# A change to a kernel

A Trainium2 kernel in raw Bass. Each change is traced through the code before it is run; then its result is given, and at the end why.

## The inputs

The reference program's inputs, by name, type and shape:

~~~text
x: float32 [2, 1024, 256]
cond_256: float32 [2, 64]
mask_SxS_bk1: bool [1024, 1024]
L0_cond_rms_w: float32 [256]
L0_cond_wg_W: float32 [256, 8]
L0_cond_wg_b: float32 [8]
L0_cond_gg_W: float32 [64, 8]
L0_cond_gg_b: float32 [8]
L0_cond_W1: float32 [8, 256, 512]
L0_cond_b1: float32 [8, 512]
L0_cond_W2: float32 [8, 512, 512]
L0_cond_b2: float32 [8, 512]
L0_cond_W3: float32 [8, 512, 256]
L0_cond_b3: float32 [8, 256]
L0_attn_Wqkv: float32 [256, 768]
L0_attn_bqkv: float32 [768]
L0_attn_Wg: float32 [256, 682]
L0_attn_bg: float32 [682]
L0_attn_Wu: float32 [256, 682]
L0_attn_bu: float32 [682]
L0_attn_Wd: float32 [682, 256]
L0_attn_bd: float32 [256]
L0_attn_g1: float32 [256]
L0_attn_b1: float32 [256]
L0_attn_g2: float32 [256]
L0_attn_b2: float32 [256]
L0_cond2_Wq: float32 [256, 256]
L0_cond2_Wk: float32 [256, 256]
L0_cond2_Wv: float32 [256, 256]
L0_cond2_Wo: float32 [256, 256]
L0_cond2_rms_scale: float32 [256]
L0_cond2_Wc: float32 [512, 64]
L0_cond2_bc: float32 [512]
L0_ffn_gate_w: float32 [16, 256]
L0_ffn_w_gate: float32 [16, 256, 128]
L0_ffn_w_up: float32 [16, 256, 128]
L0_ffn_w_down: float32 [16, 128, 256]
L0_ffn_sw_gate: float32 [256, 128]
L0_ffn_sw_up: float32 [256, 128]
L0_ffn_sw_down: float32 [128, 256]
~~~

## The kernel

This version passes the check below. Parts that the changes do not touch are left out, as marked.

~~~python
from contextlib import ExitStack
import concourse.bass as bass
from concourse import mybir
ALU = mybir.AluOpType
ACT = mybir.ActivationFunctionType
F32 = mybir.dt.float32
F32R = mybir.dt.float32r
BF16 = mybir.dt.bfloat16
I32 = mybir.dt.int32
U32 = mybir.dt.uint32
U8 = mybir.dt.uint8
AX = mybir.AxisListType
P = 128
GT = 512
ET = 256
# ... lines 16 to 19 left out
        self.eng, self.sem, self.base, self.k = eng, sem, 0, 0
# ... lines 21 to 27 left out
def adaln_block(nc, d, out):
    T, D = d["x"].shape
    B = d["cond"].shape[0]
    S = T // B
    C = d["cond"].shape[1]
    NT, KC, G = T // P, D // P, T // GT
    TG = GT // P
    NB = NT // B
    E1, _, M1 = d["W1"].shape
# ... lines 37 to 47 left out
    with ExitStack() as ctx:
        def sem(name):
            return ctx.enter_context(nc.semaphore(name))
        def sb(name, shape, dt=F32):
            return ctx.enter_context(nc.sbuf_tensor(name, shape, dt))
# ... lines 53 to 55 left out
        act_hi = sb("act_hi", [P, KC, T], F32R)
        act_lo = sb("act_lo", [P, KC, T], F32R)
        actT = (act_hi, act_lo)
        y = sb("y", [P, NT, D])
        TILES = 2 * T // ET + 2 * (E1 - 2) + 2
        LONG = (TILES + T // ET) * ET
        x_rows = nc.dram_tensor("x_rows", [LONG, D], F32, kind="Internal").ap()
        y_rows = nc.dram_tensor("y_rows", [LONG, D], F32, kind="Internal").ap()
        top2 = sb("top2", [P, NT, 8])
        place = sb("place", [P, NT, 2], U32)
        tiles = sb("tiles", [P, 3, E1], I32)
        dve_chain = Chain(None, sem("dve_chain"))
        turned, hi_done, lo_done = sem("tr_turned"), sem("tr_hi"), sem("tr_lo")
        turns_done = [0]
        gate_sems = []
        x_tok = d["x"].rearrange("(i p) d -> p i d", p=P)
        def norm_rows(chain, act_req, act_ack, n_done, var_ap, tmp, eps, scale=1.0):
            chain.link(chain.eng.tensor_scalar(tmp, var_ap, scale, eps, ALU.mult, ALU.add))
            chain.eng.tensor_copy(tmp, tmp).then_inc(act_req, 1)
            chain.eng.wait_ge(act_ack, n_done)
            chain.link(chain.eng.reciprocal(tmp, tmp))
        def stage_gate1(load_weights):
            def sem(name):
# ... lines 79 to 84 stand in the diff
            filled, selected, ranked, placed, scattered = (sem(f"g1_{x}") for x in (
                "filled", "selected", "ranked", "placed", "scattered"))
            root_in, root, ein, eout = sem("g1_rootin"), sem("g1_root"), sem("g1_ein"), sem("g1_eout")
            with ExitStack() as st:
                def sbl(name, shape, dt=F32):
                    return st.enter_context(nc.sbuf_tensor(name, shape, dt))
                xT = sbl("g1_xTraw", [P, KC, T])
                xk = sbl("g1_xtok", [P, NT, D])
                junk = sbl("g1_junk", [P, D])
                lgT = sbl("g1_lgT", [E1, T])
                wg = sbl("g1_wg", [P, KC, E1])
                rw = sbl("g1_rw", [P, KC])
                wgh, wgl = sbl("g1_wgh", [P, KC, E1], F32R), sbl("g1_wgl", [P, KC, E1], F32R)
                bia, bib = sbl("g1_ba", [P, E1]), sbl("g1_bb", [P, E1])
                gg = sbl("g1_gg", [C, E1])
                cT, cTb = sbl("g1_cT", [C, B]), sbl("g1_cTb", [C, B, P])
# ... lines 101 to 110 left out
                thr, tri8 = sbl("g1_thr", [P, T // ET]), sbl("g1_tri8", [P, E1, E1])
                cmp_, nt, bt = sbl("g1_cmp", [P, E1, T // ET]), sbl("g1_nt", [P, E1]), sbl("g1_bt", [P, E1])
                pf = sbl("g1_pf", [P, NT, 2])
                ones, tri = sbl("g1_ones", [P, P], BF16), sbl("g1_tri", [P, P], BF16)
                zero = sbl("g1_zero", [P, D])
                block = st.enter_context(nc.Block())
                @block.sync
                def _(sp):
                    sp.dma_start(wg[:, :, :], d["wg_W"].rearrange("(k p) e -> p k e", p=P)).then_inc(w_in, 16)
                    sp.dma_start(rw[:, :], d["rms_w_cols"]).then_inc(w_in, 16)
                    sp.dma_start(bia[:, :], d["wg_b"].partition_broadcast(P)).then_inc(w_in, 16)
                    sp.dma_start(bib[:, :], d["gg_b"].partition_broadcast(P)).then_inc(w_in, 16)
                    sp.dma_start(gg[:, :], d["gg_W"]).then_inc(w_in, 16)
                    sp.dma_start(cT[:, :], d["condT"]).then_inc(w_in, 16)
                    for g in range(G):
                        sp.dma_start(xT[:, :, g * GT:(g + 1) * GT],
                                     d["xT"].rearrange("(k p) t -> p k t", p=P)[:, :, g * GT:(g + 1) * GT]).then_inc(loaded[g], 16)
                    sp.wait_ge(idn, 8)
                    rows = x_rows[0:TILES * ET, :].rearrange("(p n) d -> p n d", p=P)
                    part = TILES * ET // P // 4
                    for n in range(4):
# ... lines 132 to 137 stand in the diff
                    pool.wait_ge(idn, 1)
                    pool.affine_select(out=ident[:, :], in_=ident[:, :], compare_op=ALU.not_equal, fill=1.0,
                                       base=0, pattern=[[-1, P]], channel_multiplier=1).then_inc(idn, 1)
                    pool.iota(io[:, :], pattern=[[1, E1]], base=0, channel_multiplier=0,
                              allow_small_or_imprecise_dtypes=True).then_inc(idn, 1)
                    pool.iota(thr[:, :], pattern=[[ET, T // ET]], base=0, channel_multiplier=0,
                              allow_small_or_imprecise_dtypes=True).then_inc(idn, 1)
                    pool.memset(ones[:, :], 1.0).then_inc(idn, 1)
                    pool.memset(tri[:, :], 1.0).then_inc(idn, 1)
                    pool.memset(tri8[:, :, :], 1.0).then_inc(idn, 1)
                    pool.memset(zero[:, :], 0.0).then_inc(idn, 1)
                    pool.wait_ge(idn, 8)
                    pool.affine_select(out=tri[:, :], in_=tri[:, :], compare_op=ALU.is_gt, fill=0.0,
                                       base=0, pattern=[[1, P]], channel_multiplier=-1).then_inc(idn, 1)
                    pool.affine_select(out=tri8[:, :, :], in_=tri8[:, :, :], compare_op=ALU.is_gt, fill=0.0,
                                       base=0, pattern=[[1, E1], [-1, E1]], channel_multiplier=0).then_inc(idn, 1)
                    pool.wait_ge(filled, 16 * 4)
                    pool.wait_ge(placed, 1)
                    pool.wait_ge(tok_in, 16)
                    for i in range(NT):
                        for n in range(2):
                            pool.indirect_dma_start(
# ... lines 160 to 165 stand in the diff
                    act.wait_ge(tok_in, 16)
                    for i in range(NT):
                        if i:
                            act.wait_ge(sq, i)
                        act.activation(junk[:, :], xk[:, i, :], ACT.Square,
                                       accum_out=ss[:, i:i + 1]).then_inc(sq, 1)
                    for g in range(G):
                        act.wait_ge(flat, g + 1)
                        act.activation(lgT[:, g * GT:(g + 1) * GT], ps[3 + g][0:E1, :], ACT.Copy).then_inc(flat_out, 1)
                    act.wait_ge(root_in, 1)
                    act.activation(r[:, :], r[:, :], ACT.Sqrt).then_inc(root, 1)
                    act.wait_ge(ein, 1)
                    act.activation(w8[:, :, :], z[:, :, :], ACT.Exp).then_inc(eout, 1)
                @block.vector
                def _(dve):
                    ch = dve_chain.on(dve)
                    dve.wait_ge(w_in, 96)
# ... lines 183 to 186 left out
                    dve.tensor_copy(cTb[:, :, :], cT[:, :].unsqueeze(2).to_broadcast([C, B, P])).then_inc(wready, 1)
# ... lines 188 to 197 left out
                    ch.link(dve.tensor_tensor(bb[:, :, :], ps[1][:, 0:B * E1].rearrange("p (b e) -> p b e", b=B),
                                              bia[:, :].unsqueeze(1).to_broadcast([P, B, E1]), ALU.add))
                    dve.wait_ge(logit, 1)
                    ch.link(dve.tensor_tensor(z[:, :, :], ps[0][:, 0:NT * E1].rearrange("p (i e) -> p i e", i=NT),
                                              r[:, :].unsqueeze(2).to_broadcast([P, NT, E1]), ALU.mult))
                    for b in range(B):
                        ch.link(dve.tensor_tensor(z[:, b * NB:(b + 1) * NB, :], z[:, b * NB:(b + 1) * NB, :],
                                                  bb[:, b, :].unsqueeze(1).to_broadcast([P, NB, E1]), ALU.add))
                    ch.link(dve.tensor_reduce(mx[:, :], z[:, :, :], AX.X, ALU.max))
                    dve.tensor_tensor(z[:, :, :], z[:, :, :], mx[:, :].unsqueeze(2).to_broadcast([P, NT, E1]),
# ... lines 208 to 211 left out
                    ch.link(dve.tensor_tensor(w8[:, :, :], w8[:, :, :],
                                              sm[:, :].unsqueeze(2).to_broadcast([P, NT, E1]), ALU.mult))
# ... lines 214 to 222 left out
                    for n in range(2):
                        ch.link(dve.tensor_tensor(oh[n][:, :, :], io[:, :].unsqueeze(1).to_broadcast([P, NT, E1]),
# ... lines 225 to 230 left out
                    ch.link(dve.tensor_tensor(cmp_[:, :, :], cnt[:, :].unsqueeze(2).to_broadcast([P, E1, T // ET]),
                                              thr[:, :].unsqueeze(1).to_broadcast([P, E1, T // ET]), ALU.is_gt))
                    ch.link(dve.tensor_reduce(nt[:, :], cmp_[:, :, :], AX.X, ALU.add))
                    ch.link(dve.tensor_scalar(nt[:, :], nt[:, :], 2.0, None, ALU.max))
                    ch.link(dve.tensor_tensor(tri8[:, :, :], tri8[:, :, :],
                                              nt[:, :].unsqueeze(1).to_broadcast([P, E1, E1]), ALU.mult))
                    ch.link(dve.tensor_reduce(bt[:, :], tri8[:, :, :], AX.X, ALU.add))
                    ch.link(dve.tensor_copy(tiles[:, 0, :], nt[:, :]))
                    ch.link(dve.tensor_copy(tiles[:, 1, :], bt[:, :]))
                    ch.link(dve.tensor_reduce(sm[:, 0:1], nt[:, :], AX.X, ALU.add))
                    ch.link(dve.tensor_scalar(tiles[:, 2, 0:1], sm[:, 0:1], -1.0, float(LONG // ET - 1),
                                              ALU.mult, ALU.add))
                    ch.link(dve.tensor_scalar(bt[:, :], bt[:, :], float(ET), float(ET), ALU.mult, ALU.add))
                    ch.link(dve.tensor_tensor(pos[:, :, :], ps[2][:, 0:NT * E1].rearrange("p (i e) -> p i e", i=NT),
                                              bt[:, :].unsqueeze(1).to_broadcast([P, NT, E1]), ALU.add))
# ... lines 246 to 248 left out
                    dve.tensor_copy(place[:, :, :], pf[:, :, :]).then_inc(placed, 1)
# ... lines 250 to 272 left out
                    for k in range(1, NT):
                        pe.matmul(ps[2][:, k * E1:NT * E1], ones[:, :],
                                  sel[:, 0:NT - k, :].rearrange("p i e -> p (i e)"), start=False, stop=k == NT - 1)
                    pe.matmul(ps[2][:, NT * E1:(NT + 1) * E1], ones[:, :], selsum[:, :],
                              start=False, stop=True, skip_group_check=True).then_inc(ranked, 1)
        O2, O3 = KC * M1, KC * M1 + MC * M1
        NW = O3 + MC * D
        PARTS = ((0, O2, KC), (O2, O3, MC), (O3, NW, MC))
        def expert1_loader(raw, rawb, rawb3, win):
            def load_weights(sp, e):
                for n, (name, (o, o_end, c)) in enumerate(zip(("W1", "W2", "W3"), PARTS)):
                    src = d[name].rearrange("e (c p) n -> p e c n", p=P)[:, bass.ds(e, 1), :, :]
                    sp.dma_start(raw[:, o:o_end].rearrange("p (a c n) -> p a c n", a=1, c=c), src).then_inc(win[n], 16)
                    if n == 0:
                        for m in range(2):
                            sp.dma_start(rawb[:, m:m + 1, :], d[f"b{m + 1}_cols"][:, bass.ds(e, 1), :]).then_inc(win[n], 16)
                    if n == 2:
                        sp.dma_start(rawb3[:, :], d["b3"].rearrange("e d -> (e d)")[bass.ds(e * D, D)]
                                     .partition_broadcast(P)).then_inc(win[n], 16)
            return load_weights
        def stage_experts1(raw, rawb, rawb3, win, load_weights):
            wsp, wch = sem("e1_wsplit"), sem("e1_dve")
# ... lines 295 to 301 stand in the diff
            assert TT * D == GT and 2 * ET == GT and KC * ET == GT
            with ExitStack() as st:
                def sbl(name, shape, dt=F32):
                    return st.enter_context(nc.sbuf_tensor(name, shape, dt))
                w = [[sbl(f"e1_w{p}{h}", [P, NW], F32R) for h in "hl"] for p in range(2)]
                h1 = [sbl(f"e1_h1{h}", [P, MC, ET], F32R) for h in "hl"]
# ... lines 308 to 314 stand in the diff
                def experts(eng, between, step):
                    def turn(t, last):
                        for par in range(2):
                            e = bass.ds(2 * t + par, 1)
                            count = eng.value_load(tiles[0:1, 0, e], min_val=2, max_val=T // ET)
                            first = eng.value_load(tiles[0:1, 1, e], min_val=0, max_val=TILES - 3)
                            step(first, par, 1 - par, (t, par, last))
                            between(t, par, last)
                            with eng.Fori(1, count) as i:
                                step(first + i, par, par, None)
                    with eng.Fori(0, E1 // 2 - 1) as t:
                        turn(t, False)
                    turn(E1 // 2 - 1, True)
                    count = eng.value_load(tiles[0:1, 0, E1 - 1:E1], min_val=2, max_val=T // ET)
                    first = eng.value_load(tiles[0:1, 1, E1 - 1:E1], min_val=0, max_val=TILES - 3)
                    return first + count
                def load_rows(eng, n):
                    eng.dma_start(tile4(xg), rows(x_rows, n)).then_inc(xin, 16)
                rows = lambda v, n: v.rearrange("(n j p) d -> p n j d", p=P, j=TT)[:, bass.ds(n, 1), :, :]
                tile4 = lambda v: v[:, :, :].unsqueeze(1)
                @block.sync
                def _(sp):
                    def store_rows(n):
                        sp.wait_ge(o_add, n + 2)
                        sp.dma_start(rows(y_rows, n), tile4(yo)).then_inc(stored, 16)
                    def step(n, par, par3, _):
                        store_rows(n)
                    def between(t, par, last):
# ... lines 343 to 345 left out
                        sp.wait_ge(wsp, 3 * (e + 2))
                        load_weights(sp, e + 2)
                    sp.wait_ge(wsp, 3)
                    load_weights(sp, 1)
# ... lines 350 to 352 left out
                def _(pe):
                    def turn_rows(n):
                        pe.wait_ge(xin, (n + 1) * 16)
                        for k in range(KC):
                            for j in range(TT):
                                last = pe.transpose(ps[5][:, k * ET + j * P:k * ET + (j + 1) * P],
                                                    xg[:, j, k * P:(k + 1) * P], ident[:, :])
                        last.then_inc(xturned, 1)
                    def hidden(wt, o, kc, src, n, half):
                        for m in range(MC):
# ... lines 363 to 365 left out
                            bank = ps[c // 2][:, (c % 2) * ET:(c % 2 + 1) * ET]
                            for k in range(kc):
                                if half and m == 0 and k % 2 == 0:
                                    pe.wait_ge(h_s, (n + 1) * CP + k // 2 + 1)
                                for i, (a, b) in enumerate(PASSES):
                                    last = pe.matmul(bank, wt[a][:, o + k * M1 + m * P:o + k * M1 + (m + 1) * P],
                                                     src[b][:, k, :], start=k + i == 0, stop=k == kc - 1 and i == 2)
                            last.then_inc(h_ps, 1)
                    def layer3(wt, n):
                        pe.wait_ge(h_s, (n + 1) * CP)
                        pe.wait_ge(o_add, n + 1)
                        for j in range(TT):
                            for i, (k, (a, b)) in enumerate((k, p) for k in range(MC) for p in PASSES):
                                last = pe.matmul(ps[4][:, j * D:(j + 1) * D], h2[a][:, k, j * P:(j + 1) * P],
                                                 wt[b][:, O3 + k * D:O3 + (k + 1) * D],
                                                 start=i == 0, stop=i == 3 * MC - 1)
# ... lines 382 to 392 stand in the diff
                    n = experts(pe, lambda *_: None, step)
                    layer3(w[1], n)
                @block.scalar
                def _(act):
                    act.nop().then_inc(evac, CH)
                    def rows_hi(n):
                        act.wait_ge(xturned, n + 1)
                        act.activation(xs[0][:, :, :], ps[5][:, :].rearrange("p (k t) -> p k t", k=KC),
# ... lines 401 to 407 stand in the diff
                                rows_hi(n + 1)
                            if c % 2 == 0:
                                act.wait_ge(h_ps, n * CH + c + 2)
                                act.wait_ge(h_s, n * CP + c // 2 + 1)
                            act.activation(u[:, c // 2, c % 2, :], ps[c // 2][:, (c % 2) * ET:(c % 2 + 1) * ET],
                                           ACT.Relu, bias=bias[:, par, c // MC, c % MC:c % MC + 1]).then_inc(evac, 1)
                    load_rows(act, 1)
                    rows_hi(0)
                    experts(act, lambda *_: None, step)
                @block.gpsimd
                def _(pool):
                    for v in (h2[0][:, :, :], h2[1][:, :, :], w[1][0][:, O3:NW], w[1][1][:, O3:NW]):
# ... lines 420 to 431 stand in the diff
                            k = 2 * (c % (CP // 2))
                            pool.wait_ge(h_hi, n * CP + c + 1)
# ... lines 434 to 441 stand in the diff
                    ch = Chain(dve, wch)
                    dve.nop().then_inc(o_add, 1)
                    dve.nop().then_inc(stored, 16)
                    def split_weights(par, e, n):
                        o, o_end, _ = PARTS[n]
                        dve.wait_ge(win[n], (e + 1) * (48, 16, 32)[n])
                        if n == 0:
                            ch.link(dve.tensor_copy(bias[:, par, :, :], rawb[:, :, :]))
                        if n == 2:
                            ch.link(dve.tensor_copy(bias3[:, par, :], rawb3[:, :]))
                        ch.link(dve.tensor_copy(w[par][0][:, o:o_end], raw[:, o:o_end]))
                        dve.tensor_tensor(w[par][1][:, o:o_end], raw[:, o:o_end], w[par][0][:, o:o_end],
                                          ALU.subtract).then_inc(wsp, 1)
                    def rows_lo(n):
                        dve.wait_ge(xhi, n + 1)
                        dve.tensor_tensor(xs[1][:, :, :], ps[5][:, :].rearrange("p (k t) -> p k t", k=KC),
                                          xs[0][:, :, :], ALU.subtract).then_inc(xsp, 1)
# ... lines 459 to 463 left out
                    def output(n, par3):
                        dve.wait_ge(o_ps, n + 1)
                        dve.wait_ge(stored, (n + 1) * 16)
                        dve.tensor_tensor(yo[:, :, :], ps[4][:, :].rearrange("p (j d) -> p j d", j=TT),
                                          bias3[:, par3, :].unsqueeze(1).to_broadcast([P, TT, D]),
                                          ALU.add).then_inc(o_add, 1)
                    def step(n, par, par3, at):
                        def next_weights(part):
                            if at is not None and not (at[2] and at[1]):
                                if part == 0:
                                    ch.base, ch.k = before + (2 * at[0] + at[1]) * 5, 0
                                split_weights(1 - par, 2 * at[0] + at[1] + 1, part)
                        for c in range(CP // 2):
                            hi(n, c)
                        next_weights(0)
                        output(n, par3)
                        rows_lo(n + 1)
                        next_weights(1)
# ... lines 482 to 491 stand in the diff
        def weights_split(dve, ch, pairs, done):
            for raw, hi, lo in pairs:
                ch.link(dve.tensor_copy(hi, raw))
                dve.tensor_tensor(lo, raw, hi, ALU.subtract).then_inc(done, 1)
        def norm_root(chain, req, var_ap, tmp, eps, scale=1.0):
            chain.eng.tensor_scalar(tmp, var_ap, scale, eps, ALU.mult, ALU.add).then_inc(req, 1)
        def stage_linear_attention(qp, ff_raw, ff_in):
            gathered = [sem(f"la_in{g}") for g in range(G)]
            w_in, wsp, ones, gin = sem("la_win"), sem("la_wsplit"), sem("la_ones"), sem("la_gin")
            half, summed = sem("la_half"), sem("la_summed")
            qps, qact, qsum, qhi = sem("la_qps"), sem("la_qact"), sem("la_qsum"), sem("la_qhi")
            kps, kt, ke, ksum, khi = sem("la_kps"), sem("la_kt"), sem("la_ke"), sem("la_ksum"), sem("la_khi")
            qlo, klo = [sem(f"la_qlo{n}") for n in range(2)], [sem(f"la_klo{n}") for n in range(2)]
            kvps, kvdone, nps, nuse = sem("la_kvps"), sem("la_kvdone"), sem("la_nps"), sem("la_nuse")
            rreq, root, normed, densum = sem("la_rreq"), sem("la_root"), sem("la_normed"), sem("la_densum")
            n0 = turns_done[0]
            turns_done[0] += 2 * KC * G
            with ExitStack() as st:
                def sbl(name, shape, dt=F32):
                    return st.enter_context(nc.sbuf_tensor(name, shape, dt))
                two = sbl("la_two", [P, NT, 2, D])
                raw = sbl("la_raw", [P, KC, 3 * D])
# ... lines 514 to 558 left out
                def _(sp):
                    sp.dma_start(raw[:, :, :], d["Wqkv"].rearrange("(k p) n -> p k n", p=P)).then_inc(w_in, 16)
# ... lines 561 to 567 left out
                def _(pe):
# ... lines 569 to 601 left out
                    def keys_values(i):
                        low_parts(pe, klo, i, NT)
                        b, first, fin = i // NB, i % NB == 0, i % NB == NB - 1
                        if i == 0:
                            pe.wait_ge(ones, 6)
                        if b and first:
                            pe.wait_ge(kvdone, b)
                        for c in range(KC):
                            for n, (p_, q_) in enumerate(PASSES):
                                last = pe.matmul(ps[5 + c][:, 0:LW], kt_s[i % 2][p_][:, c * P:(c + 1) * P],
                                                 kt_s[i % 2][q_][:, D:D + LW], start=first and n == 0,
# ... lines 613 to 624 left out
                    pe.wait_ge(wsp, 1)
# ... lines 626 to 695 left out
                def _(pool):
# ... lines 697 to 702 left out
                    for i in range(NT):
                        for n in range(2):
                            pool.indirect_dma_start(
                                out=two[:, i, n, :], out_offset=None, in_=y_rows,
                                in_offset=bass.IndirectOffsetOnAxis(ap=place[:, i, n:n + 1], axis=0))\
# ... lines 708 to 714 left out
                def _(dve):
# ... lines 716 to 783 left out
                    weights_split(dve, ch, [(raw[:, :, :], w[0][:, :, :], w[1][:, :, :])], wsp)
# ... lines 785 to 821 left out
        def group_rows(row):
            return row.unsqueeze(1).to_broadcast([P, TG, D])
# ... lines 824 to 836 left out
        def stage_feed_forward(raw, raw_in):
            d_in, wsp, gin, bin_, padded = (sem(f"ff_{x}") for x in ("din", "wsplit", "gin", "bin", "padded"))
# ... lines 839 to 843 left out
            with ExitStack() as st:
                def sbl(name, shape, dt=F32):
                    return st.enter_context(nc.sbuf_tensor(name, shape, dt))
# ... lines 847 to 872 left out
                def _(pe):
                    def up(s):
                        g, m = s // FC, s % FC
                        for v, (wt, bank) in enumerate(((wg, ps[s % 2]), (wu, ps[2 + s % 2]))):
                            if s == 0:
                                pe.wait_ge(wsp, v + 1)
# ... lines 879 to 885 left out
                    def down(g):
                        if g == 0:
                            pe.wait_ge(wsp, 3)
# ... lines 889 to 961 left out
                def _(dve):
# ... lines 963 to 967 left out
                    for n, wt in enumerate((wg, wu)):
                        dve.wait_ge(raw_in[n], 16)
                        weights_split(dve, ch, [(raw[n][:, :, :], wt[0][:, :, 0:F], wt[1][:, :, 0:F])], wsp)
# ... lines 971 to 1006 left out
                    for s in range(NS):
# ... lines 1008 to 1010 left out
                        if s == 0:
                            dve.wait_ge(d_in, 32)
                            weights_split(dve, ch, [(rawd[:, :, :], wd[0][:, :, :], wd[1][:, :, :])], wsp)
# ... lines 1014 to 1027 left out
        def stage_project(kT, v_tok, n_live, live_at, mbias, pen, identb):
            w_in, wsp = sem("pj_win"), sem("pj_wsplit")
            qps, qhi, qlo, vps, vev = (sem(f"pj_{x}") for x in ("qps", "qhi", "qlo", "vps", "vev"))
            m_in, cnt_in, cnt_ps, mready, cset = (sem(f"pj_{x}") for x in ("min", "cntin", "cntps", "mready", "cset"))
            with ExitStack() as st:
                def sbl(name, shape, dt=F32):
                    return st.enter_context(nc.sbuf_tensor(name, shape, dt))
                raw = sbl("pj_raw", [P, 3, KC, D])
# ... lines 1036 to 1045 left out
                def _(sp):
                    for n, name in enumerate(("WqT", "WkT", "WvT")):
                        sp.dma_start(raw[:, n, :, :], d[name].rearrange("(k p) n -> p k n", p=P)).then_inc(w_in, 16)
# ... lines 1049 to 1055 left out
                def _(pe):
                    u = 0
                    for n in range(2):
                        pe.wait_ge(wsp, n + 1)
# ... lines 1060 to 1069 left out
                    pe.wait_ge(wsp, 3)
# ... lines 1071 to 1091 left out
                def _(dve):
                    ch = dve_chain.on(dve)
                    for n in range(3):
                        dve.wait_ge(w_in, 48)
                        weights_split(dve, ch, [(raw[:, n, :, :], w[0][:, n, :, :], w[1][:, n, :, :])], wsp)
# ... lines 1097 to 1127 left out
        def stage_attention(kT, v_tok, n_live, live_at, mbias, pen, identb, load_ahead):
# ... lines 1129 to 1132 left out
            with ExitStack() as st:
                def sbl(name, shape, dt=F32):
                    return st.enter_context(nc.sbuf_tensor(name, shape, dt))
                hm = sbl("at_hm", [P, HC])
                ones = sbl("at_ones", [P, HC])
                assert KC * T == B * KC * HC * P
# ... lines 1139 to 1150 left out
                NSTEP = QT * KC
# ... lines 1152 to 1156 left out
                at = lambda s: (s // NSTEP, (s % NSTEP) // KC, s % KC)
                hs = lambda c: slice(c * HC, (c + 1) * HC)
                def key_tile(eng, part, b, c, jt):
                    return eng.tensor_tensor(
                        kb[part][:, b, c, :, :],
                        kT[part][:, c, bass.ds(b * S + jt * P, P)].unsqueeze(1).to_broadcast([P, HC, P]),
                        hm[:, :].unsqueeze(2).to_broadcast([P, HC, P]), ALU.mult)
# ... lines 1164 to 1167 left out
                def _(pe):
                    n = nc.tensor.value_load(n_live[0:1, 0:1], min_val=1, max_val=QT)
                    pe.nop().then_inc(ptps, 2)
                    def scores(j, s):
                        b, u, c = at(s)
# ... lines 1173 to 1180 left out
                        for h2 in range(HC // HB):
# ... lines 1182 to 1185 left out
                            last = pe.matmul(bank[:, :], identb[:, :],
                                             mb[:, u, :].unsqueeze(1).to_broadcast([P, HB, P]),
# ... lines 1188 to 1196 left out
                    def values(j, s):
                        b, u, c = at(s)
# ... lines 1199 to 1206 left out
                    with pe.Fori(0, n) as j:
# ... lines 1208 to 1217 left out
                def _(act):
                    n = nc.scalar.value_load(n_live[0:1, 0:1], min_val=1, max_val=QT)
# ... lines 1220 to 1225 left out
                    with act.Fori(0, n) as j:
# ... lines 1227 to 1233 left out
                def _(pool):
                    n = nc.gpsimd.value_load(n_live[0:1, 0:1], min_val=1, max_val=QT)
# ... lines 1236 to 1249 left out
                    def scale(j, s):
                        b, u, c = at(s)
# ... lines 1252 to 1254 left out
                        pool.tensor_tensor(acc[:, b, u, hs(c), :], acc[:, b, u, hs(c), :],
                                           pn[:, s % 2, NP:NP + HC].unsqueeze(2).to_broadcast([P, HC, HD + 1]),
                                           ALU.mult).then_inc(scaled, 1)
                    def factor(j, s):
                        b, u, c = at(s)
# ... lines 1260 to 1268 left out
                    with pool.Fori(0, n) as j:
                        jt = nc.gpsimd.value_load(live_at[0:1, bass.ds(j, 1)], min_val=0, max_val=QT - 1)
# ... lines 1271 to 1273 left out
                        pool.tensor_copy(vb[:, :, :, 0:HD], v_tok[:, :, :].rearrange("p (b q) (h e) -> p b q h e", b=B, e=HD)
                                         [:, :, bass.ds(jt, 1), :, :].rearrange("p b q h e -> p (b q) h e")).then_inc(vb_set, 1)
# ... lines 1276 to 1284 left out
                def _(dve):
                    n = nc.vector.value_load(n_live[0:1, 0:1], min_val=1, max_val=QT)
# ... lines 1287 to 1289 left out
                    LAG = 4
                    def add(j, s):
                        b, u, c = at(s)
# ... lines 1293 to 1298 left out
                    with dve.Fori(0, n) as j:
                        jt = nc.vector.value_load(live_at[0:1, bass.ds(j, 1)], min_val=0, max_val=QT - 1)
# ... lines 1301 to 1303 left out
                        dve.tensor_copy(mb[:, :, :], mbias[:, :, bass.ds(jt * P, P)]).then_inc(mb_set, 1)
                        for s in range(NS):
                            b, u, c = at(s)
# ... lines 1307 to 1319 left out
                            dve.tensor_tensor(pn[:, s % 2, 0:NP].rearrange("p (h t) -> p h t", t=P), scr(s),
                                              mn[:, s % 2, :].unsqueeze(2).to_broadcast([P, HC, P]),
# ... lines 1322 to 1327 left out
                    for b in range(B):
                        last = dve.tensor_tensor(rc[:, b * QT:(b + 1) * QT, :], rc[:, b * QT:(b + 1) * QT, :],
                                                 pen[:, :].unsqueeze(2).to_broadcast([P, QT, NH]), ALU.add)
                    last.then_inc(fin, 1)
                    dve.wait_ge(fin, 2)
                    for i in range(B * QT):
                        dve.tensor_tensor(v_tok[:, i, :].rearrange("p (h e) -> p h e", e=HD),
                                          acc[:, i // QT, i % QT, :, 0:HD],
                                          rc[:, i, :].unsqueeze(2).to_broadcast([P, NH, HD]), ALU.mult)
        def stage_condition(xc, comb, pre, loaded, e2_raw, e2_w, e2_in, e2_split):
            raw, wc, cT, bc, rs, gw = pre
            names = ("sil", "csb", "mod", "wsp", "ops", "copied", "sq", "rreq", "root", "normed", "sq2",
                     "rturned", "rhi", "rlo", "gsq", "groot", "gnormed", "gps", "gsp", "lps", "zin", "zout", "root2", "flat", "flatout")
            (sil, csb, modp, wsp, ops, copied, sq, rreq, root, normed, sq2,
# ... lines 1342 to 1344 left out
            with ExitStack() as st:
                def sbl(name, shape, dt=F32):
                    return st.enter_context(nc.sbuf_tensor(name, shape, dt))
# ... lines 1348 to 1351 left out
                lgT = sbl("cd_lgT", [E2, T])
# ... lines 1353 to 1359 left out
                def _(pe):
# ... lines 1361 to 1398 left out
                    pe.wait_ge(wsp, 1)
# ... lines 1400 to 1456 left out
                def _(dve):
                    ch = dve_chain.on(dve)
                    bc3 = lambda v: v.unsqueeze(2).to_broadcast([P, NT, E2])
# ... lines 1460 to 1476 left out
                    dve.tensor_copy(cb[:, :, :], cT[:, :].unsqueeze(2).to_broadcast([C, B, P])).then_inc(csb, 1)
                    weights_split(dve, ch, [(raw[:, :, :], w[0][:, :, :], w[1][:, :, :])], wsp)
# ... lines 1479 to 1534 left out
        def load_expert2(sp, raw, win, e, slot):
            for name, o, c, n in (("w_gate", 0, KC, H2), ("w_up", OU, KC, H2), ("w_down", OD, 1, D)):
                src = d[name].rearrange("e (c p) n -> p e c n", p=P)[:, bass.ds(e, 1), :, :]
                sp.dma_start(raw[:, slot, o:o + c * n].rearrange("p (a c n) -> p a c n", a=1, c=c),
                             src).then_inc(win[slot], 16)
        def stage_experts2(comb, raw, w, win, wsp):
            names = ("dve", "hps", "sil", "h32", "hhi", "hsp", "ops", "used", "out")
            dch, hps, sil, h32d, hhi, hsp, ops, used, stored = (sem(f"e2_{x}") for x in names)
            LAG = 2
# ... lines 1544 to 1546 left out
            with ExitStack() as st:
                def sbl(name, shape, dt=F32):
                    return st.enter_context(nc.sbuf_tensor(name, shape, dt))
# ... lines 1550 to 1553 left out
                def _(sp):
                    with sp.Fori(1, E2 // 2) as t:
                        for slot in range(2):
                            sp.wait_ge(wsp, 2 * t - 1 + slot)
                            load_expert2(sp, raw, win, 2 * t + slot, slot)
                    sp.wait_ge(wsp, E2 - 1)
                    for name, o, c, n in (("sw_gate", 0, KC, H2), ("sw_up", OU, KC, H2), ("sw_down", OD, 1, D)):
                        sp.dma_start(raw[:, 0, o:o + c * n].rearrange("p (c n) -> p c n", c=c),
                                     d[name].rearrange("(c p) n -> p c n", p=P)).then_inc(win[0], 16)
# ... lines 1563 to 1568 left out
                def _(pe):
                    def up(s, step, e):
                        par, g = (s // G) % 2, s % G
                        if g == 0:
                            pe.wait_ge(wsp, e + 1)
# ... lines 1574 to 1591 left out
                    with pe.Fori(0, E2 // 2) as t:
# ... lines 1593 to 1599 left out
                def hidden_steps(eng, body):
                    for s in range(LAG):
                        body(s, s, None, 0, False)
                    with eng.Fori(0, E2 // 2 - 1) as t:
# ... lines 1604 to 1610 left out
                def _(act):
                    act.nop().then_inc(sil, 2)
                    def body(s, step, *_):
                        if s is None:
# ... lines 1615 to 1620 left out
                def _(pool):
                    def body(s, step, *_):
                        if s is None:
# ... lines 1624 to 1629 left out
                def _(dve):
                    dve.nop().then_inc(h32d, 2)
                    dve.nop().then_inc(used, 4)
                    def split(par, loads, ch):
                        dve.wait_ge(win[par], 48 * loads)
                        ch.link(dve.tensor_copy(w[par][0][:, :], raw[:, par, :]))
                        dve.tensor_tensor(w[par][1][:, :], raw[:, par, :], w[par][0][:, :], ALU.subtract).then_inc(wsp, 1)
                    chains = [Chain(dve, dch), Chain(dve, sem("e2_dve2"))]
                    def body(s, step, out_s, t, last_turn):
                        if s is not None:
                            dve.wait_ge(sil, step + 3)
                            dve.wait_ge(hps, 2 * step + 2)
                            if out_s is not None:
# ... lines 1643 to 1647 left out
                        if out_s is not None:
                            g = out_s % G
                            first = (step - LAG) * TG
                            for j in range(TG):
                                i = g * TG + j
                                dve.wait_ge(ops, first + j + 1)
                                dve.wait_ge(used, first + 1)
                                dve.scalar_tensor_tensor(out=y[:, i, :], in0=ps[4 + j][:, 0:D],
                                                         scalar=comb[:, i, bass.ds(2 * t + out_s // G, 1)],
                                                         in1=y[:, i, :], op0=ALU.mult, op1=ALU.add).then_inc(used, 1)
                            if g == G - 1 and s is not None:
                                par = out_s // G
                                if not (last_turn and par):
                                    chains[par].base, chains[par].k = t, 0
                                    split(par, t + 2, chains[par])
                    hidden_steps(dve, body)
        with ExitStack() as st:
            raw1 = [st.enter_context(nc.sbuf_tensor(f"e1_raw{n}", shape, F32))
                    for n, shape in (("", [P, NW]), ("b", [P, 2, MC]), ("b3", [P, D]))]
            win1 = [sem(f"e1_win{n}") for n in range(3)]
            load_weights = expert1_loader(*raw1, win1)
            stage_gate1(load_weights)
            stage_experts1(*raw1, win1, load_weights)
        qp = [sb(f"qp{h}", [P, KC, T], F32R) for h in "hl"]
        with ExitStack() as st:
            ff_raw = [st.enter_context(nc.sbuf_tensor(f"ff_raw{n}", [P, KC, F], F32)) for n in range(2)]
            ff_in = [sem(f"ff_in{n}") for n in range(2)]
            stage_linear_attention(qp, ff_raw, ff_in)
            stage_feed_forward(ff_raw, ff_in)
        v_tok = sb("v_tok", [P, NT, D])
        pre = (sb("cd_raw", [P, KC, D]), sb("cd_wc", [C, 2 * D]), sb("cd_cT", [C, B]), sb("cd_bc", [P, 2 * D]),
               sb("cd_rs", [P, D]), sb("cd_gw", [E2, D]))
        e2_raw = sb("e2_raw", [P, 2, NW2])
        pre_in, e2_in, e2_split = sem("cd_loaded"), [sem(f"e2_in{n}") for n in range(2)], sem("e2_split")
        def load_ahead(sp):
            raw, wc, cT, bc, rs, gw = pre
            sp.dma_start(cT[:, :], d["condT"]).then_inc(pre_in, 16)
            sp.dma_start(gw[:, :], d["gate_w"]).then_inc(pre_in, 16)
            sp.dma_start(raw[:, :, :], d["WoT"].rearrange("(k p) n -> p k n", p=P)).then_inc(pre_in, 16)
            sp.dma_start(wc[:, :], d["WcT"]).then_inc(pre_in, 16)
            sp.dma_start(bc[:, :], d["bc"].partition_broadcast(P)).then_inc(pre_in, 16)
            sp.dma_start(rs[:, :], d["rms_scale"].partition_broadcast(P)).then_inc(pre_in, 16)
            for slot in range(2):
                load_expert2(sp, e2_raw, e2_in, slot, slot)
        with ExitStack() as st:
            def sbm(name, shape, dt=F32):
                return st.enter_context(nc.sbuf_tensor(name, shape, dt))
            kT = [sbm(f"kT{h}", [P, KC, T], F32R) for h in "hl"]
# ... lines 1696 to 1704 left out
def kernel(**inputs):
# ... lines 1706 to 1711 left out
    arrays = {
        "x": x.reshape(-1, x.shape[-1]), "xT": x.reshape(-1, x.shape[-1]).T,
        "cond": a["cond_256"], "condT": a["cond_256"].T, "mask": a["mask_SxS_bk1"].view(np.int32),
# ... lines 1715 to 1719 left out
        "WqT": a["L0_cond2_Wq"].T, "WkT": a["L0_cond2_Wk"].T, "WvT": a["L0_cond2_Wv"].T,
        "WoT": a["L0_cond2_Wo"].T, "rms_scale": a["L0_cond2_rms_scale"], "WcT": a["L0_cond2_Wc"].T,
# ... lines 1722 to 1730 left out
    def cols(v):
        return v[:v.size // P * P].reshape(-1, P).T
# ... lines 1733 to 1742 left out
~~~

## The check

Each version is built for the chip and then run in the instruction-level simulator with its race detector on. The run must end, and the outputs must be finite and agree with the reference within bounds. A version can fail by a data race, a semaphore race, a deadlock, NaN or inf, wrong values, a read of memory that it has not written, or a refusal by the build. The simulator fills memory that was never written with NaN and refuses most reads of bytes that still belong to an earlier tile.

## Change 1, to the kernel above

~~~diff
--- before.py
+++ after.py
@@ -79,6 +79,7 @@
                 gate_sems.append(nc.alloc_semaphore(name=name))
                 return gate_sems[-1]
             loaded, tok_in, w_in = [sem(f"g1_xT{g}") for g in range(G)], sem("g1_x"), sem("g1_w")
+            unused = sem("g1_unused")
             idn, flat, flat_out = sem("g1_ident"), sem("g1_flat"), sem("g1_flatout")
             wready, asplit = sem("g1_wready"), sem("g1_split")
             sq, logit, cbias = sem("g1_sq"), sem("g1_logit"), sem("g1_cbias")
@@ -132,6 +133,13 @@
                         sp.dma_start(rows[:, n * part:(n + 1) * part, :],
                                      zero[:, :].unsqueeze(1).to_broadcast([P, part, D])).then_inc(filled, 16)
                     load_weights(sp, 0)
+                    sp.wait_ge(placed, 1)
+                    count = sp.value_load(tiles[0:1, 0, E1 - 1:E1], min_val=2, max_val=T // ET)
+                    first = sp.value_load(tiles[0:1, 1, E1 - 1:E1], min_val=0, max_val=TILES - 3)
+                    with sp.Fori(first + count + 1, LONG // ET) as n:
+                        for j in range(ET // P):
+                            sp.dma_start(y_rows.rearrange("(n j p) d -> p n j d", p=P, j=ET // P)[:, bass.ds(n, 1), j, :],
+                                         zero[:, :].unsqueeze(1)).then_inc(unused, 16)
                 @block.gpsimd
                 def _(pool):
                     pool.memset(ident[:, :], 0.0).then_inc(idn, 1)
@@ -160,6 +168,8 @@
                                 out=x_rows, out_offset=bass.IndirectOffsetOnAxis(ap=place[:, i, n:n + 1], axis=0),
                                 in_=xk[:, i, :], in_offset=None).then_inc(scattered, 16)
                     pool.wait_ge(scattered, 16 * 2 * NT)
+                    left = pool.value_load(tiles[0:1, 2, 0:1], min_val=1, max_val=LONG // ET)
+                    pool.wait_ge(unused, left * (16 * ET // P))
                 @block.scalar
                 def _(act):
                     act.dma_start(xk[:, :, :], x_tok).then_inc(tok_in, 16)
@@ -295,7 +305,6 @@
             xin, xturned, xhi, xsp = sem("e1_xin"), sem("e1_xturned"), sem("e1_xhi"), sem("e1_xsplit")
             h_ps, evac, h_hi, h_s = sem("e1_hps"), sem("e1_evac"), sem("e1_hhi"), sem("e1_hsplit")
             o_ps, o_add, stored, zeroed = sem("e1_ops"), sem("e1_oadd"), sem("e1_stored"), sem("e1_zeroed")
-            unused = sem("e1_unused")
             CH = 2 * MC
             CP = CH // 2
             TT = ET // P
@@ -308,7 +317,7 @@
                 h2 = [sbl(f"e1_h2{h}", [P, MC, ET], F32R) for h in "hl"]
                 u = sbl("e1_u", [P, CP, 2, ET])
                 xg, xs = sbl("e1_xg", [P, TT, D]), [sbl(f"e1_xs{h}", [P, KC, ET], F32R) for h in "hl"]
-                yo, nobody = sbl("e1_yo", [P, TT, D]), sbl("e1_nobody", [P, TT, D])
+                yo = sbl("e1_yo", [P, TT, D])
                 bias, bias3 = sbl("e1_bias", [P, 2, 2, MC]), sbl("e1_bias3", [P, 2, D])
                 nc.clear_and_free_semaphores(gate_sems)
                 block = st.enter_context(nc.Block())
@@ -382,11 +391,13 @@
                         last.then_inc(o_ps, 1)
                     def step(n, par, par3, at):
                         if at is not None:
-                            pe.wait_ge(wsp, (2 * at[0] + at[1] + 1) * 3)
+                            pe.wait_ge(wsp, (2 * at[0] + at[1]) * 3 + 1)
                         pe.wait_ge(xsp, n + 1)
                         hidden(w[par], 0, KC, xs, n, 0)
                         layer3(w[par3], n)
                         turn_rows(n + 1)
+                        if at is not None:
+                            pe.wait_ge(wsp, (2 * at[0] + at[1]) * 3 + 3)
                         hidden(w[par], O2, MC, h1, n, 1)
                     turn_rows(0)
                     pe.wait_ge(zeroed, 5)
@@ -401,7 +412,7 @@
                                        ACT.Copy).then_inc(xhi, 1)
                     def step(n, par, par3, at):
                         if at is not None:
-                            act.wait_ge(wsp, (2 * at[0] + at[1] + 1) * 3)
+                            act.wait_ge(wsp, (2 * at[0] + at[1]) * 3 + 1)
                         load_rows(act, n + 2)
                         for c in range(CH):
                             if c == MC:
@@ -420,12 +431,6 @@
                         pool.memset(v.bitcast(F32), 0.0).then_inc(zeroed, 1)
                     pool.memset(bias3[:, 1, :], 0.0).then_inc(zeroed, 1)
                     pool.nop().then_inc(h_s, CP)
-                    pool.memset(nobody[:, :, :], 0.0).then_inc(zeroed, 1)
-                    pool.wait_ge(zeroed, 6)
-                    count = pool.value_load(tiles[0:1, 0, E1 - 1:E1], min_val=2, max_val=T // ET)
-                    first = pool.value_load(tiles[0:1, 1, E1 - 1:E1], min_val=0, max_val=TILES - 3)
-                    with pool.Fori(first + count + 1, LONG // ET) as n:
-                        pool.dma_start(rows(y_rows, n), tile4(nobody)).then_inc(unused, 16)
                     def step(n, par, par3, _):
                         for c in range(CP):
                             h = (h1, h2)[c // (CP // 2)]
@@ -434,8 +439,6 @@
                             pool.tensor_tensor(h[1][:, k:k + 2, :], u[:, c, :, :], h[0][:, k:k + 2, :],
                                                ALU.subtract).then_inc(h_s, 1)
                     n = experts(pool, lambda *_: None, step)
-                    left = pool.value_load(tiles[0:1, 2, 0:1], min_val=1, max_val=LONG // ET)
-                    pool.wait_ge(unused, left * 16)
                     pool.wait_ge(stored, n * 16 + 32)
                 @block.vector
                 def _(dve):
@@ -482,10 +485,11 @@
                         for c in range(CP // 2, CP):
                             hi(n, c)
                         next_weights(2)
-                    for n in range(3):
+                    split_weights(0, 0, 0)
+                    rows_lo(0)
+                    for n in range(1, 3):
                         split_weights(0, 0, n)
                     before = ch.k
-                    rows_lo(0)
                     dve.wait_ge(zeroed, 5)
                     n = experts(dve, lambda *_: None, step)
                     output(n, 1)
~~~

### Trace

1. The diff, hunk by hunk.
 - A semaphore `unused` is made in `stage_gate1`, through the local `sem` that appends to `gate_sems`.
 - On sync, after `load_weights(sp, 0)`: a wait on `placed`, two loads from `tiles`, and a `Fori` that writes `zero` over `y_rows`.
 - On gpsimd, after the scatter wait: a load of `tiles[0:1, 2, 0:1]` and a wait on `unused`.
 - The expert stage loses its own `unused` and the buffer `nobody`.
 - PE `step`: the wait on `wsp` becomes 3e+1, with a second wait of 3e+3 before the second `hidden`.
 - ACT `step`: the wait on `wsp` becomes 3e+1.
 - Gpsimd in the expert stage loses a memset, a wait on `zeroed`, the zeroing loop and the final wait on `unused`.
 - DVE prologue: `rows_lo(0)` moves between weight part 0 and parts 1 and 2.

2. Shapes of the new DMA. ET // P = 2. `y_rows` viewed as `p n j d` and indexed `[:, bass.ds(n, 1), j, :]` gives [128, 1, D]. `zero[:, :].unsqueeze(1)` is [128, 1, D]. Both are F32, so sync needs no cast, and partitions lead on both sides. j = 0 and 1 cover rows n·256 to n·256+255.

3. Who writes `zero` and `tiles` before sync reads them? `zero` comes from `pool.memset(zero[:, :], 0.0).then_inc(idn, 1)`, and sync has already passed `sp.wait_ge(idn, 8)`. `tiles` is written on DVE by three `ch.link(...)` instructions, all ahead of the `tensor_copy(place...)` that increments `placed`. Chain's body is left out, but its use between dependent instructions (`nt` written, then read) shows that a link completes before the next one goes on. `sp.wait_ge(placed, 1)` therefore follows completed writes of `tiles`. Gpsimd reads `tiles` after its own `placed` wait.

4. Trip count against the waited count. Let N be the sum of `nt`. The last expert's first plus count is N, because `bt` is an exclusive prefix sum. The loop runs n = N+1 to LONG/ET−1, which is LONG/ET−1−N trips. `tiles[:, 2, 0:1]` is sm·(−1) + LONG//ET − 1, the same number. Each trip adds 2·16 = 32, and `16 * ET // P` is 32. If `left` is 5, there are ten DMAs, 160 increments and a wait for 160. The wait needs every increment, so the Trainium skill's DMA warning about two DMAs filling one count (a smaller threshold passing before an earlier DMA has landed) does not bite.

5. Could the clear of `gate_sems` meet a live increment? Gpsimd leaves the gate block only after the full count, and `nc.clear_and_free_semaphores(gate_sems)` comes in the next stage. The clear follows every increment.

6. Do the zeroed rows overlap stored rows? `bt` becomes ET·bt + ET, so a tile's x rows sit one tile up, and `step` n stores `y_rows` tile n holding the result of the preceding step. The steps are 0 to N−1, and the return value N gives a last `output(n, 1)`, so stores reach at most tile N. Zeroing starts at N+1. It is also finished before the expert block starts, so both the place and the time separate them. n at most LONG/ET−1 is in bounds.

7. Can the gate stage block? Sync waits on `placed` after issuing all its loads, the four `filled` DMAs and expert 0's weights. DVE needs only loads issued earlier. Gpsimd's wait on `filled` is also met by earlier sync DMAs. Nothing needed for `placed` stands after the new wait.

8. PE waits. `split_weights` adds one to `wsp` per part: W1, W2, W3, in that order. For e = 0, PE waits for 1, then reads `w[0]` from column 0, which is W1, hi and lo; the low part carries the increment and the high part is linked ahead of it. `layer3(w[par3], 0)` with par3 = 1 reads the memset zeros, under `pe.wait_ge(zeroed, 5)`. Then it waits for 3 and reads `O2`, which is W2. For e = 1 the values are 4 and 6, and its first `layer3` reads expert 0's W3, covered by the earlier wait for 3. Later trips have `at` None and layer3 on the same expert's W3, covered by 3e+3. For the last expert, E1−1, the values are 3·E1−2 and 3·E1, exactly the total of all the splits.

9. Does the ACT wait of 3e+1 cover its bias? `bias[:, par, :, :]` is copied in full, both layers, under `n == 0`, linked ahead of the part-0 increment. It is covered. ACT also issues `load_rows(act, n + 2)` earlier now. Does that overwrite `xg` too soon? With the one-tile shift, load 1 feeds `turn_rows(0)` and load n+2 feeds `turn_rows(n + 1)`. ACT has run `rows_hi(n)`, which waited for `xturned` n+1, so `xg` was already read. That order does not rest on `wsp`.

10. DVE prologue. `rows_lo(0)` needs `xhi` 1, from `rows_hi(0)`, from `turn_rows(0)`, from `load_rows(act, 1)`; none of these waits for `wsp`. So parts 1 and 2 follow without a cycle, and PE's mid-step wait for 3 is met by DVE instructions that stand before `experts`. `rows_lo` uses no link, so `before` is 2+1+2 = 5 in either order, matching the 5 per expert in `ch.base`. `rows_lo` writes `xs[1]`, which no memset touches, so its place ahead of `dve.wait_ge(zeroed, 5)` is harmless.

11. In a middle turn, could the mid-step wait close a cycle? Expert e's parts are all split during the first step of expert e−1, and count is at least 2, so at least one whole DVE step follows them before expert e's first step. Part 2 there follows `hi(n, c)` for the second half, which depends on PE's second `hidden` for e−1, waiting only on e−1's own weights. No cycle appears.

12. Removed gpsimd waits. `pool.wait_ge(zeroed, 6)` went, and it used to order the memsets of `h2[1]` before gpsimd's own later writes there. The Trainium skill on GPSIMD warns that consecutive Pool instructions are not a barrier between cores. Does another line order them? Each gpsimd `tensor_tensor` follows `pool.wait_ge(h_hi, ...)`; those increments come from DVE's `hi`, run only inside `experts` after `dve.wait_ge(zeroed, 5)`. Five memsets remain: four from the loop and `bias3`. The order holds through DVE, and both waits for 5 can be met.

13. Overwriting the other parity's weights. DVE's part 0 for e+1 follows `hi` of the first half of step n, after PE's layer 1 of that step and so after its earlier matmuls. The Trainium skill states that MATMULs complete in program order. Lower wait thresholds do not change this.

14. Weighing. No fault was found on any schedule. The riskiest new access is PE's layer-1 read of W1 after only 3e+1, closed by the part order in `split_weights`; next is gpsimd's rewrite of `h2[1]`, closed by `h_hi` behind `dve.wait_ge(zeroed, 5)`. Small doubt remains over the left-out body of `hi` and the rest of Chain. The forecast is a pass.

Verdict before the run: it passes the check (chance of passing: 89 in 100).

### Result

The version passed the check.

## Why change 1 passed

A near version failed with a data race:

~~~text
RaceCondition: Single-core race (core 0)
WRITE(e1_w1h) without proper synchronization with prior op READ(g1_zero) that updates y_unused to 480, but this WRITE only waited on y_unused >= 0. The prior op is SDMA packets on HWDGE queue of SP (qSPDynamicHW) engines 0,1,2,3,4,5,6,7,8,9,10,11,12,13,14,15 (#49 on engine 0).
Prior Instruction I-110 :  SP DMACopy out=[dt.float32@y_rows_set:R[SP_tmp_108][[256, 128], [1, 256]], R64[SP_bcreg1_lo:SP_bcreg1_hi]] in=[dt.float32@g1_zero_set:[[256, 128], [1, 256]], R64[SP_bcreg1_lo:SP_bcreg1_hi]] queue=qSPDynamicHW mode=Copy oob_is_err=True cce_op=AluOpType.bypass single_packet=False ant_dge_precooked=True  update:S[y_unused]+=16
[cut]
~~~

From that version to this one (the hunks that bear on the fault; 3 others are left out):

~~~diff
--- before.py
+++ after.py
@@ -168,4 +169,6 @@
                                 in_=xk[:, i, :], in_offset=None).then_inc(scattered, 16)
                     pool.wait_ge(scattered, 16 * 2 * NT)
+                    left = pool.value_load(tiles[0:1, 2, 0:1], min_val=1, max_val=LONG // ET)
+                    pool.wait_ge(unused, left * (16 * ET // P))
                 @block.scalar
                 def _(act):
@@ -437,6 +440,4 @@
                                                ALU.subtract).then_inc(h_s, 1)
                     n = experts(pool, lambda *_: None, step)
-                    left = pool.value_load(tiles[0:1, 2, 0:1], min_val=1, max_val=LONG // ET)
-                    pool.wait_ge(unused, left * (16 * TT))
                     pool.wait_ge(stored, n * 16 + 32)
                 @block.vector
~~~

The easiest place to break was the source buffer of the new DMAs, `zero`. It belongs to the gate stage's `ExitStack`, so its bytes can go to an expert-stage buffer as soon as that stage closes. Issuing on sync does not mean that the reads are done.

`pool.wait_ge(unused, left * (16 * ET // P))` inside the gate block keeps it right. The loop adds 2·16 = 32 per trip, and the wait asks for 32 per trip, so it needs every increment. The Trainium skill on DMA says that only the full count means all data has landed; a DMA that has landed has finished reading its source.

The near version had the same wait only after `experts(pool, ...)`, in the next stage. Its message names the pair: READ of `g1_zero` by an SP DMA, WRITE of `e1_w1h`, which had waited for `y_unused >= 0`. `e1_w1h` is `w[1][0]`; the writer's instruction is cut, likely `pool.memset` of `w[1][0][:, O3:NW]`. Moving the wait ahead of the block's end removed the race.

The deciding rule comes from the message and the code: a buffer that sync's DMAs read may be reused by another engine only after a wait that shows those DMAs' reads are done. Before the change the source was `nobody`, an expert-stage buffer whose wait ended in the same stage. The pass settles nothing about the chip.

The trace in hindsight. The forecast was right. The fact that decides it stands in step 5, "Gpsimd leaves the gate block only after the full count", with the count from step 4, whose example for a `left` of 5 is 5 trips, 10 DMAs, 160 increments. But step 5 uses it only for the semaphore clear and step 6 only for `y_rows`. No step asks who reuses the bytes of `zero`, and step 14 names the W1 read as the riskiest access, so the real risk was closed only by implication. Steps 12 and 13 rest on the left-out body of `hi`, and steps 3 and 10 on the left-out body of Chain. The pass settles those doubts for the simulator.

To carry over. When DMAs are moved to an earlier stage and read a buffer scoped to that stage, check that their full completion count is waited for before the stage closes, not only before their destination is used.
